# A change to a kernel

A Trainium2 kernel in raw Bass. Each change is traced through the code before it is run; then its result is given, and at the end why.

## The inputs

From the reference program:

~~~python
kernel_name = 'mk_early_fusion_embed_d1_tok_img1024_r4_62ab1b'
~~~

The reference program's inputs, by name, type and shape:

~~~text
x: float32 [16, 256, 64, 2]
x_txt: int32 [16, 128]
L0_tok_log_dt: float32 [256]
L0_tok_inv_A_real: float32 [256, 64]
L0_tok_A_imag: float32 [256, 64]
L0_tok_B_ri: float32 [256, 64, 2]
L0_txt_W: float32 [256, 50257]
L0_txt_b: float32 [256]
L0_attn_w_qkv: float32 [256, 768]
L0_attn_w_out: float32 [256, 256]
L0_attn_b_out: float32 [256]
L0_ffn_router_w: float32 [16, 256]
L0_ffn_router_bias: float32 [16]
L0_ffn_up_proj: float32 [16, 256, 128]
L0_ffn_gate_proj: float32 [16, 256, 128]
L0_ffn_down_proj: float32 [16, 128, 256]
L0_ffn_sh_gate: float32 [256, 256]
L0_ffn_sh_up: float32 [256, 256]
L0_ffn_sh_down: float32 [256, 256]
~~~

## The kernel

This version passes the check below. Parts that the changes do not touch are left out, as marked.

~~~python
import concourse.bass as bass
from concourse import mybir
from contextlib import ExitStack
import math
P = 128
NB = 16
D = 256
NS = 256
N = 64
NT = 128
T = NS + NT
TT = T // P
VOCAB = 50257
NH, DH = 16, 16
QW = 64
MROW = 48
NE = 16
ED = 128
EPS = 1e-5
ROOTS = 12
SPLIT = -4096
LOG2E = 1.4426950408889634
ROUND = 12582912.0
LN2_HI, LN2_LO = 0.693359375, -2.12194440e-4
EXP_TERMS = 7
MAGIC = 1597463007.0
LA = 4
LB = D // LA
HC = 32
NCH = P // HC
SP_TOK = 56
SP_LEAD = 16
TU = 8
TOPK = 2
SLOTS = TT * TOPK
REG = NB * T + P
XROWS = NE * REG + P
NTILE = NB * T * TOPK // P + NE
ROWS_AT = 9
OWN = "DVE works the table out from counts, and none of its values can lie outside"
TG = 4
PAR_STEPS = 30
WT_STEP = PAR_STEPS + 1
POST_STEPS = 23
OUT_STEPS = 3 + 20 + 6 + 2 + 4
LN_STEPS = 20 + 1
F_READS = [1, 1] + [1] * 3 + [3] * 3 + [1, 1, 2, 2] * 3
O_READS = [1] * 13 + [2] + [1] * 4
X_USE, V_USE, QK_USE, SPLIT_USE = 0, 2, 5, 8
NORM_USE, ATT_USE, PROJ_USE, X2_USE, ROUTE_USE, FFN_USE, RANK_USE, DOWN_USE = 0, 3, 5, 8, 10, (11, 14), 13, 16
def reads(uses, u, n):
    return sum(uses[n:u:2])
def val(b, per, c, step=2):
    i, off = b
    return off * per + c if i is None else i * (step * per) + (off * per + c)
def is_batch(b, n):
    return b[0] is None and b[1] == n
def batch_index(b):
    i, off = b
    return off if i is None else i * 2 + off
def half(b, per):
    i, off = b
    return (off // 2 + 1) * per if i is None else i * per + (off // 2 + 1) * per
class Steps:
    def __init__(self, eng, sem, per):
        self.eng, self.sem, self.per = eng, sem, per
    def start(self, b):
        self.b, self.k = b, 0
    def add(self, ins):
        self.k += 1
        ins.then_inc(self.sem, 1)
    def done(self):
        self.eng.wait_ge(self.sem, val(self.b, self.per, self.k))
    def __call__(self, ins):
        self.add(ins)
        self.done()
    def end(self):
        assert self.k == self.per, (self.k, self.per)
def build(nc, x, x_txt, log_dt, inv_A_real, A_imag, B_ri, txt_W, txt_b, w_qkv, w_out, b_out,
# ... lines 80 to 83 left out
    ALU, ACT, AX = mybir.AluOpType, mybir.ActivationFunctionType, mybir.AxisListType
    V, S, PE = nc.vector, nc.scalar, nc.tensor
    ctx = ExitStack()
    with ctx:
        def sb(name, shape, dt=f32):
            return ctx.enter_context(nc.sbuf_tensor(name, shape, dt))
        def sem(name):
            return ctx.enter_context(nc.semaphore(name))
        text_d = nc.dram_tensor("text_d", (NB * NT, D), f32, kind="Internal").ap()
        x_d = nc.dram_tensor("x_d", (XROWS, D), f32, kind="Internal").ap()
        y_d = nc.dram_tensor("y_d", (NTILE * P, D), f32, kind="Internal").ap()
        h2_d = nc.dram_tensor("h2_d", (NB, T, D), f32, kind="Internal").ap()
        kern_d = nc.dram_tensor("kern_d", (P, 2, NB, D), f32, kind="Internal").ap()
# ... lines 97 to 120 left out
        xn = sb("xn", [P, TT, D])
        xnT = sb("xnT", [P, 2, T])
        attn = sb("attn", [P, TT, D])
        attnT = sb("attnT", [P, 2, T])
        h1 = sb("h1", [P, TT, D])
        xn2 = sb("xn2", [P, TT, D])
        xn2T = sb("xn2T", [P, 2, T])
        h2 = sb("h2", [P, TT, D])
        hid = sb("hid", [P, 2, T])
# ... lines 130 to 151 left out
        def take(words, pattern, **kw):
            a = arena[:, at[0]:at[0] + words].rearrange(pattern, **kw)
            at[0] += words
            return a
        with nc.sbuf_tensor("ssm_arena", [P, 32512], f32) as arena:
            xin = take(NB * 2 * 2 * N, "p (c s w) -> p c s w", c=NB, s=2)
            CB = [take(NB * P, "p (c h) -> p c h", c=NB) for _ in range(2)]
            PW = take(9 * 2 * P, "p (k r h) -> p k r h", k=9, r=2)
            VV = [[take(HC * LB, "p (h b) -> p h b", h=HC) for _ in range(2)] for _ in range(2)]
            CC = [[take(HC * NB * LA, "p (h c a) -> p h c a", h=HC, c=NB) for _ in range(2)] for _ in range(2)]
            TM = [take(HC * LB // 2, "p (h b) -> p h b", h=HC) for _ in range(4)]
            KS = [take(512, "p (h b) -> p h b", h=8) for _ in range(3)]
# ... lines 164 to 166 left out
        with ExitStack() as attention:
            st = attention.enter_context(nc.sbuf_tensor("st", [P, TT, 2, NH, QW], f32))
            QT, KT, VP = [], [], []
            for n in range(2):
                QT.append(attention.enter_context(nc.sbuf_tensor(f"QT{n}", [P, 8, T], f32r)))
                KT.append(attention.enter_context(nc.sbuf_tensor(f"KT{n}", [P, NH, T], f32r)))
            for n in range(2):
                VP.append(attention.enter_context(nc.sbuf_tensor(f"VP{n}", [P, TT, NH, 32], f32)))
            EX = attention.enter_context(nc.sbuf_tensor("EX", [P, 6, T], f32))
            OT = attention.enter_context(nc.sbuf_tensor("OT", [P, 4, T], f32))
        arena = ctx.enter_context(nc.sbuf_tensor("moe_arena", [P, 32512], f32))
# ... lines 178 to 204 left out
        bank = [ctx.enter_context(nc.psum_tensor(f"bank{n}", [P, 512], f32)) for n in range(8)]
        BS, BP, BM = bank[0:4], bank[4:6], bank[6:8]
# ... lines 207 to 240 left out
        max_ready = sem("max_ready")
        exp_done = sem("exp_done")
        pv_done = sem("pv_done")
        ot_ready = sem("ot_ready")
        xn2_ready = sem("xn2_ready")
        tanh_done = sem("tanh_done")
        h2_out = sem("h2_out")
        oh_ready = sem("oh_ready")
        pos_ready = sem("pos_ready")
        x_scat = sem("x_scat")
        post_dve = sem("post_dve")
        tab_full = sem("tab_full")
        tails = sem("tails")
        w_exp = sem("w_exp")
        pw_exp = sem("pw_exp")
        x_in = [sem(f"x_in{n}") for n in range(TG)]
        t_full = [sem(f"t_full{n}") for n in range(4)]
        xT_done, th_done, hT_done = sem("xT_done"), sem("th_done"), sem("hT_done")
        sg_done, hd_done, yb_done = sem("sg_done"), sem("hd_done"), sem("yb_done")
        y_out = [sem(f"y_out{n}") for n in range(TG)]
        pr_done = sem("pr_done")
        y_in = [sem(f"y_in{n}") for n in range(TG)]
        h_in = [sem(f"h_in{n}") for n in range(TG)]
        mix1, mix2 = sem("mix1"), sem("mix2")
        passed = {eng: sem(f"passed_{n}") for eng, n in ((nc.sync, "sp"), (nc.gpsimd, "pool"), (nc.vector, "dve"))}
        out_st = [sem(f"out_st{n}") for n in range(TG)]
        def parts_value(part, b, f, o, c):
            if part == "F":
                return c if is_batch(b, 0) else val(b, f + o, c - o)
            return val(b, f + o, c + (f if is_batch(b, NB - 1) else 2 * f))
        def filled(part, b, u):
            return parts_value(part, b, len(F_READS), len(O_READS), u + 1)
        def was_read(part, b, u, n):
            return parts_value(part, b, reads(F_READS, len(F_READS), n), reads(O_READS, len(O_READS), n),
                               reads(F_READS if part == "F" else O_READS, u, n))
        def wait_filled(eng, part, b, u):
            eng.wait_ge(m_full, filled(part, b, u))
        def wait_read(eng, part, b, first, last):
            for u in range(max(first, last - 1), last + 1):
                eng.wait_ge(m_read[u % 2], was_read(part, b, u + 1, u % 2))
        def wait(eng, s, v):
            if not isinstance(v, int) or v > 0:
                eng.wait_ge(s, v)
        def pass_on(eng):
            eng.sem_inc(passed[eng], 1)
        O_AT = {0: ["norm"], 2: ["attnT"], 3: ["proj"], **{4 + n: [f"root-{TT * n + t}" for t in range(TT)]
                for n in range(ROOTS // TT)}, 9: ["xn2T"], 10: ["router", "ffn0"], 12: ["rank", "ffn1"], 14: ["down"]}
        F1_AT = {15: ["xnT", "v-0"], NH: ["v-1", "v-2"]}
        F2_AT = {-1: ["qk-0", "residual"], 1: ["qk-1"], 3: ["qk-2"], **{s: [f"split-{s - 4}"] for s in range(4, 16)}}
        def all_of(*tables):
            return [name for table in tables for names in table.values() for name in names]
        def stage(name):
            kind, _, n = name.partition("-")
            return kind, int(n or 0)
        def in_pairs(batch, eng, peeled=1):
            for off in range(2 * peeled):
                batch((None, off))
            with eng.Fori(peeled, NB // 2 - 1) as i:
                for off in (0, 1):
                    batch((i, off))
            for off in (NB - 2, NB - 1):
                batch((None, off))
        def in_fours(tile, count, eng, behind=0):
            for off in range(TG):
                tile((None, off))
            with eng.Fori(1, count // TG) as i:
                for off in range(TG):
                    tile((i, off))
            for off in range(count, count + behind):
                tile((None, off))
        def earlier(t, n):
            return t[0], t[1] - n
        def index(t):
            i, off = t
            return off if i is None else i * TG + off
        def tv_(t, c):
            return val(t, 1, c, TG)
        def ring(t, c=1):
            i, off = t
            return 16 * c * (off // TG + 1) if i is None else i * (16 * c) + 16 * c * (off // TG + 1)
        def in_range(t, lo, hi):
            return t[0] is not None or lo <= t[1] < hi
        def gather(eng, b, first, count, signal):
            i, off = b
            if first in (0, SP_TOK):
                if not (is_batch(b, 0) or is_batch(b, 1)):
                    eng.wait_ge(signal[off % 2], half((i, off - 2), 16 * (SP_TOK if first == 0 else NT - SP_TOK)))
                    pass_on(eng)
            eng.wait_ge(s_ids, 16)
            with eng.Fori(0, count // TU) as j:
                at_ = [j * TU + (batch_index(b) * NT + first + n) for n in range(TU)]
                _, cols = nc.values_load_multi_w_load_instructions(ids[0:1, bass.ds(at_[0], TU)], [eng.engine], min_val=0, max_val=VOCAB - 1)
                for t, col in zip(at_, cols):
                    eng.dma_start(text_d[bass.ds(t, 1), :], txt_W[:, bass.ds(col, 1)].rearrange("h o -> o h"),
                                  allow_slow_non_contiguous=True).then_inc(signal[off % 2], 16)
        def zero_tails(eng, first):
            _, rows = nc.values_load_multi_w_load_instructions(ends[0:1, first * NE // 2:(first + 1) * NE // 2],
                                                               [eng.engine], min_val=0, max_val=NE * REG - P,
                                                               skip_runtime_bounds_check_because=OWN)
            for r in rows:
                eng.dma_start(x_d[bass.ds(r, P), :], zero).then_inc(tails, 16)
        def store_kernel(act, u):
            act.wait_ge(kern_full, u + 1)
            if u >= 4:
                act.wait_ge(kern_st[u % 4], 16 * (u // 4))
            S.copy(KS[u % 4], bank[u % 8][:, :].rearrange("p (h b) -> p h b", h=8)).then_inc(kern_ev, 1)
            act.wait_ge(kern_ev, u + 1)
            dst = kern_d[8 * u:8 * u + 8, :, :, :].rearrange("h s c (a b) -> (s c a) h b", a=LA)
            act.dma_start(dst, KS[u % 4]).then_inc(kern_st[u % 4], 16)
        def store_out(act, b):
            wait_read(act, "O", b, DOWN_USE, DOWN_USE + 1)
            dst = h2_d[bass.ds(batch_index(b), 1), :, :].rearrange("o (t p) d -> p (o t) d", p=P)
            act.dma_start(dst, h2[:]).then_inc(h2_out, 16)
        block = ctx.enter_context(nc.Block())
        @block.sync
        def _(sp):
# ... lines 357 to 397 left out
            def batch(b):
                gather(sp, b, 0, SP_LEAD, text_sp)
                if is_batch(b, 2):
                    load((None, 0))
                    load((None, 1))
                elif not any(is_batch(b, n) for n in (0, 1, 3)):
                    load((b[0], b[1] - 2))
                gather(sp, b, SP_LEAD, SP_TOK - SP_LEAD, text_sp)
# ... lines 406 to 414 left out
            def tile(t):
                if in_range(t, 0, NTILE):
                    if not in_range(t, 0, TG) or t[0] is not None:
                        sp.wait_ge(t_full[0], tv_(t, 1 - TG))
                    _, (r,) = nc.values_load_multi_w_load_instructions(
                        tab[0:1, bass.ds(index(t), 1)], [sp.engine], min_val=0, max_val=XROWS - P,
                        skip_runtime_bounds_check_because=OWN)
                    sp.dma_start(xb[t[1] % TG], x_d[bass.ds(r, P), :]).then_inc(x_in[t[1] % TG], 16)
            in_fours(tile, NTILE, sp)
            sp.wait_ge(h2_out, 16 * NB)
            def mix(t):
                if t[0] is not None:
                    sp.wait_ge(mix1, tv_(t, 1 - TG))
                sp.dma_start(hb[t[1] % TG], h2_d.rearrange("b t d -> (b t) d")[bass.ds(index(t) * P, P), :])\
                    .then_inc(h_in[t[1] % TG], 16)
# ... lines 430 to 433 left out
        def _(pool):
            pool.wait_ge(s_ids, 16)
            def scatter(b):
                pool.wait_ge(pos_ready, val(b, 1, 1))
                pass_on(pool)
                for j in range(SLOTS):
                    pool.indirect_dma_start(x_d[:, :], bass.IndirectOffsetOnAxis(ap=pos[:, j:j + 1], axis=0),
                                            xn2[:, j // TOPK, :], None).then_inc(x_scat, 16)
            def batch(b):
                gather(pool, b, SP_TOK, NT - SP_TOK, text_pool)
                if not any(is_batch(b, n) for n in range(3)):
                    scatter((b[0], b[1] - 3))
            in_pairs(batch, pool, 2)
# ... lines 447 to 449 left out
            def store(t):
                pool.wait_ge(yb_done, tv_(t, 1))
                pass_on(pool)
                pool.dma_start(y_d[bass.ds(index(t) * P, P), :], yb[t[1] % TG]).then_inc(y_out[t[1] % TG], 16)
# ... lines 454 to 456 left out
            def mix(t):
                pool.wait_ge(pr_done, tv_(t, 1))
                pass_on(pool)
                for k in range(TOPK):
                    pool.indirect_dma_start(ya[t[1] % TG][k], None, y_d[:, :],
                                            bass.IndirectOffsetOnAxis(ap=pr[t[1] % TG][:, k:k + 1], axis=0))\
                        .then_inc(y_in[t[1] % TG], 16)
            in_fours(mix, NB * TT, pool)
        @block.scalar
        def _(act):
# ... lines 467 to 484 left out
            def v_copy(b, t):
                par = b[1] % 2
                u = V_USE + t
                wait_filled(act, "F", b, u)
                if t == 0:
                    wait(act, pv_done, val(b, NH, -NH))
                S.copy(VP[par][:, t, :, 0:DH], BM[u % 2][:, 0:D].rearrange("p (h d) -> p h d", h=NH))\
                    .then_inc(m_read[u % 2], 1)
            def f_stage(b, name):
                par = b[1] % 2
                kind, t = stage(name)
                if kind == "xnT":
                    transposed(b, "F", X_USE, xnT)
                elif kind == "v":
                    v_copy(b, t)
                elif kind == "split":
                    u = SPLIT_USE + t
                    cols = slice(t // 4 * P, (t // 4 + 1) * P)
                    n = t % 2
                    wait_filled(act, "F", b, u)
                    if t % 4 < 2:
                        S.copy(QT[par][:, 4 * n:4 * n + 4, cols],
                               BM[n][:, :].rearrange("p (c q) -> p c q", c=4)).then_inc(m_read[n], 1)
                    else:
                        for odd in range(2):
                            rows = slice(64 * odd, 64 * odd + 64)
                            S.copy(KT[par][rows, 8 * n + odd:8 * n + 8:2, cols],
                                   BM[n][rows, :].rearrange("p (c q) -> p c q", c=4)).then_inc(m_read[n], 1)
            def transposed(b, part, u, dst):
                for k in range(2):
                    wait_filled(act, part, b, u + k)
                    S.copy(dst[:, k, :], BM[(u + k) % 2][:, 0:T]).then_inc(m_read[(u + k) % 2], 1)
            def o_stage(b, name):
                if name == "attnT":
                    transposed(b, "O", ATT_USE, attnT)
                elif name == "xn2T":
                    act.wait_ge(stat_ready, val(b, 2, 2))
                    wait(act, x_scat, val(b, 16 * SLOTS, 0))
                    for t in range(TT):
                        S.activation(xn2[:, t, :], h1[:, t, :], ACT.Identity, scale=factor[:, t:t + 1],
                                     bias=shift[:, t:t + 1]).then_inc(xn2_ready, 1)
                    transposed(b, "O", X2_USE, xn2T)
                elif name in ("ffn0", "ffn1"):
                    u = FFN_USE[int(name[-1])]
                    wait_filled(act, "O", b, u)
                    S.activation(tg, BM[u % 2][:, 0:T], ACT.Tanh, scale=0.5).then_inc(tanh_done, 1)
            def h1_half(b, o_b, f_b):
                for s in range(NH):
                    for name in O_AT.get(s, []) if o_b else []:
                        o_stage(o_b, name)
                    for name in F1_AT.get(s, []) if f_b else []:
                        f_stage(f_b, name)
                act.wait_ge(a_full, val(b, 49, 49))
                S.copy(mxT[:, :], BS[0][:, 0:T]).then_inc(mxt_done, 1)
                if o_b:
                    store_out(act, o_b)
                for name in F1_AT[NH] if f_b else []:
                    f_stage(f_b, name)
            def h2_half(b, f_b):
                for name in F2_AT[-1] if f_b else []:
                    f_stage(f_b, name)
                for s in range(NH):
                    for t in range(TT):
                        u = TT * s + t
                        act.wait_ge(b_full, val(b, 48, u + 1))
                        wait(act, pv_done, val(b, NH, s - 1))
                        S.activation(EX[:, u % 6, :], BS[u % 4][:, 0:T], ACT.Exp).then_inc(exp_done, 1)
                    for name in F2_AT.get(s, []) if f_b else []:
                        f_stage(f_b, name)
            act.wait_ge(presets, 7)
            for name in all_of(F1_AT, F2_AT):
                f_stage((None, 0), name)
            def batch(b):
                i, off = b
                if is_batch(b, NB - 1):
                    for n, w in enumerate((gate_proj, up_proj)):
                        for k in range(2):
                            dst = wgu[:, k, :].rearrange("p (e n m) -> p e n m", e=NE, n=2)[:, :, n, :]
                            act.dma_start(dst, w[:, k * P:(k + 1) * P, :].rearrange("e p m -> p e m")).then_inc(w_exp, 16)
                    act.dma_start(wdn.rearrange("p (e d) -> p e d", e=NE),
                                  down_proj.rearrange("e p d -> p e d")).then_inc(w_exp, 16)
                h1_half(b, None if is_batch(b, 0) else (i, off - 1),
                        None if is_batch(b, NB - 1) else (i, off + 1))
                h2_half(b, None if is_batch(b, NB - 1) else (i, off + 1))
            in_pairs(batch, act)
            for name in all_of(O_AT):
                o_stage((None, NB - 1), name)
            store_out(act, (None, NB - 1))
            act.wait_ge(post_dve, 2)
            S.activation(pw[:, :, 1], pw[:, :, 0], ACT.Exp).then_inc(pw_exp, 1)
            act.wait_ge(post_dve, POST_STEPS)
            act.wait_ge(x_scat, 16 * SLOTS * NB)
            zero_tails(act, 1)
            act.wait_ge(tab_full, 1)
            S.copy(tab[:, :], bank[0][0:1, 0:2 * P]).then_inc(pw_exp, 1)
            def tile(t):
                n = t[1] % 2
                if in_range(t, 0, NTILE):
                    act.wait_ge(t_full[0], tv_(t, 1))
                    S.copy(xT[n].rearrange("p k t -> p (k t)"), bank[n][:, 0:D]).then_inc(xT_done, 1)
                s = earlier(t, 1)
                if in_range(s, 0, NTILE):
                    act.wait_ge(t_full[1], tv_(s, 1))
# ... lines 588 to 593 left out
            def mix(t):
                act.wait_ge(mix2, tv_(t, 1))
                dst = out.rearrange("b t d -> (b t) d")[bass.ds(index(t) * P, P), :]
                act.dma_start(dst, ob[t[1] % TG]).then_inc(out_st[t[1] % TG], 16)
            in_fours(mix, NB * TT, act)
        @block.vector
        def _(dve):
# ... lines 601 to 603 left out
            def cmul(step, re, im, ur, ui, fr, fi, tmp, neg=False):
                step.add(V.tensor_tensor(tmp[0], ur, fr, ALU.mult))
                step.add(V.tensor_tensor(tmp[1], ui, fi, ALU.mult))
                step.add(V.tensor_tensor(tmp[2], ur, fi, ALU.mult))
                step(V.tensor_tensor(tmp[3], ui, fr, ALU.mult))
                step.add(V.tensor_tensor(re, tmp[0], tmp[1], ALU.subtract))
                if neg:
                    step(V.scalar_tensor_tensor(im, tmp[2], -1.0, tmp[3], ALU.mult, ALU.subtract))
                else:
                    step(V.tensor_tensor(im, tmp[2], tmp[3], ALU.add))
# ... lines 614 to 712 left out
            def moments(step, src):
                for t in range(TT):
                    step.add(V.bn_stats(bst[:, t, :], src[:, t, :]))
                step.done()
                step.add(V.memset(nwt[:, :, :], 0.0))
                for t in range(TT):
                    step.add(V.bn_aggr(mv[:, t, :], bst[:, t, :]))
                step.done()
            def root(step, k):
                step.done()
                if k == 0:
# ... lines 724 to 735 left out
            def rope(b, t):
# ... lines 737 to 766 left out
                if t == TT - 1:
                    ro.end()
            def f_stage(b, name):
                par = b[1] % 2
                kind, t = stage(name)
                if kind == "rows":
                    ln.start(b)
                    g = gbuf[par]
                    dve.wait_ge(rows_in[par], half(b, 32))
                    ln(V.tensor_tensor(g[:, 2, :], g[:, 2, :], btxt[:], ALU.add))
                    moments(ln, g)
                    for k in range(ROOTS):
                        root(ln, k)
                    ln.done()
                    for t in range(TT):
                        V.tensor_scalar(xn[:, t, :], g[:, t, :], mv[:, t, 0:1], y[:, t:t + 1],
                                        ALU.subtract, ALU.mult).then_inc(xn_ready, 1)
                    ln.end()
                elif kind == "residual":
                    V.tensor_tensor(hres[par][:], gbuf[par][:], bout[:].unsqueeze(1).to_broadcast([P, TT, D]), ALU.add)\
                        .then_inc(g_used, 1)
                elif kind == "qk":
                    rope(b, t)
            def o_stage(b, name):
                par = b[1] % 2
                if name == "norm":
                    ou.start(b)
                    for t in range(TT):
# ... lines 795 to 798 left out
                        V.tensor_tensor(attn[:, t, :].rearrange("p (h d) -> p h d", h=NH), o4[:, :, 0:DH],
                                        rs[:, t, :].unsqueeze(2).to_broadcast([P, NH, DH]), ALU.mult)\
                            .then_inc(m_read[u % 2], 1)
                elif name == "proj":
                    for t in range(TT):
                        u = PROJ_USE + t
# ... lines 805 to 808 left out
                    moments(ou, h1)
                elif name.startswith("root"):
                    k = stage(name)[1]
                    root(ou, k)
                    if k == ROOTS - 1:
                        ou.done()
                        V.scalar_tensor_tensor(shift[:], mv[:, :, 0], -1.0, y, ALU.mult, ALU.mult)\
                            .then_inc(stat_ready, 1)
                        V.tensor_copy(factor[:], y).then_inc(stat_ready, 1)
                elif name == "router":
                    u = ROUTE_USE
                    wait_filled(dve, "O", b, u)
# ... lines 821 to 839 left out
                    V.tensor_copy(ohb[:, 0:SLOTS, :], oh[:]).then_inc(oh_ready, 1)
                elif name == "rank":
                    u = RANK_USE
                    ps = BM[u % 2][:, 0:(SLOTS + 1) * NE].rearrange("p (j e) -> p j e", e=NE)
                    wait_filled(dve, "O", b, u)
                    r0 = was_read("O", b, u, u % 2)
                    V.tensor_tensor(rk[:], ps[:, 0:SLOTS, :], cum[:, :].unsqueeze(1).to_broadcast([P, SLOTS, NE]),
                                    ALU.add).then_inc(m_read[u % 2], 1)
                    dve.wait_ge(m_read[u % 2], r0 + 1)
                    V.tensor_tensor(cum[:, :], ps[:, SLOTS, :], cum[:, :], ALU.add).then_inc(m_read[u % 2], 1)
                    wait_read(dve, "O", b, u, u)
                    ou(V.tensor_tensor(rk[:], rk[:], oh[:], ALU.mult))
                    ou(V.tensor_reduce(posf[:], rk[:], AX.X, ALU.add))
                    ou.add(V.tensor_copy(pos_all[:, bass.ds(batch_index(b) * SLOTS, SLOTS)], posf[:]))
                    ou.add(V.tensor_copy(ef_all[:, bass.ds(batch_index(b) * SLOTS, SLOTS)], ef[:]))
                    V.tensor_copy(pos[:], posf[:]).then_inc(pos_ready, 1)
                    dve.wait_ge(pos_ready, val(b, 1, 1))
                    ou.done()
                    ou.end()
                elif name in ("ffn0", "ffn1"):
                    e = int(name[-1])
                    u = FFN_USE[e]
                    dve.wait_ge(tanh_done, val(b, 2, e + 1))
                    V.scalar_tensor_tensor(tu, tg, 1.0, BM[u % 2][:, 0:T], ALU.add, ALU.mult)\
                        .then_inc(m_read[u % 2], 1)
                    wait_read(dve, "O", b, u, u)
                    wait_filled(dve, "O", b, u + 1)
                    V.scalar_tensor_tensor(hid[:, e, :], tu, 0.5, BM[(u + 1) % 2][:, 0:T], ALU.mult, ALU.mult)\
                        .then_inc(m_read[(u + 1) % 2], 1)
                    wait_read(dve, "O", b, u + 1, u + 1)
                elif name == "down":
                    wait(dve, h2_out, val(b, 16, 0))
                    for n, tiles in enumerate(((0, 2), (2, 3))):
                        u = DOWN_USE + n
                        wait_filled(dve, "O", b, u)
                        lo, hi = tiles
                        V.tensor_tensor(h2[:, lo:hi, :],
                                        BM[u % 2][:, 0:(hi - lo) * D].rearrange("p (t d) -> p t d", d=D),
                                        h1[:, lo:hi, :], ALU.add).then_inc(m_read[u % 2], 1)
            def h1_half(b, o_b, f_b):
                wait(dve, mxt_done, val(b, 1, 0))
                for s in range(NH):
                    for t in range(TT):
                        u = TT * s + t
                        dve.wait_ge(a_full, val(b, 49, u + 1))
                        V.tensor_reduce(mx[:, t, 1, s:s + 1], BS[u % 4][:, 0:T], AX.X, ALU.max)\
                            .then_inc(a_read, 1)
                        if o_b and 4 <= s < 4 + ROOTS // TT:
                            o_stage(o_b, O_AT[s][t])
                    for name in O_AT.get(s, []) if o_b else []:
                        if not name.startswith("root"):
                            o_stage(o_b, name)
                    for name in F1_AT.get(s, []) if f_b else []:
                        f_stage(f_b, name)
                dve.wait_ge(a_read, val(b, 49, 48))
                V.tensor_scalar(mx[:, :, 1, :], mx[:, :, 1, :], -1.0, None, ALU.mult).then_inc(a_read, 1)
                dve.wait_ge(a_read, val(b, 49, 49))
                V.tensor_scalar(mx[:, :, 0, :].bitcast(i32), mx[:, :, 1, :].bitcast(i32), SPLIT, None,
                                ALU.bitwise_and).then_inc(max_ready, 1)
                dve.wait_ge(max_ready, val(b, 2, 1))
                V.tensor_tensor(mx[:, :, 1, :], mx[:, :, 1, :], mx[:, :, 0, :], ALU.subtract).then_inc(max_ready, 1)
                for name in F1_AT[NH] if f_b else []:
                    f_stage(f_b, name)
            def h2_half(b, f_b, rows_b):
                for name in F2_AT[-1] if f_b else []:
                    f_stage(f_b, name)
                for s in range(NH):
                    for name in F2_AT.get(s, []) if f_b else []:
                        f_stage(f_b, name)
                    if s % 4 == 1 and s > 1:
                        ot_copy(b, s // 4 - 1)
                    if s == ROWS_AT and rows_b:
                        f_stage(rows_b, "rows")
                ot_copy(b, 3)
            def ot_copy(b, g):
                dve.wait_ge(pv_done, val(b, NH, 4 * g + 4))
                V.tensor_copy(OT[:, g, :], BP[g % 2][:, 0:T]).then_inc(ot_ready, 1)
            f_stage((None, 0), "rows")
            V.memset(KT[1][:, :, :].bitcast(f32), 0.0).then_inc(presets, 1)
            for name in all_of(F1_AT, F2_AT):
                f_stage((None, 0), name)
            f_stage((None, 1), "rows")
            def batch(b):
                i, off = b
                h1_half(b, None if is_batch(b, 0) else (i, off - 1),
                        None if is_batch(b, NB - 1) else (i, off + 1))
                h2_half(b, None if is_batch(b, NB - 1) else (i, off + 1),
                        None if is_batch(b, NB - 2) or is_batch(b, NB - 1) else (i, off + 2))
            in_pairs(batch, dve)
            for name in all_of(O_AT):
                o_stage((None, NB - 1), name)
            po = Steps(dve, post_dve, 10**6)
            po.start((None, 0))
            po.add(V.memset(zero, 0.0))
            po(V.tensor_tensor(pw[:, :, 0], topv[:, :, 1], topv[:, :, 0], ALU.subtract))
            f = [rk[:, n, :] for n in range(SLOTS)]
            g = [oh[:, n, :] for n in range(SLOTS)]
            one = [posf[:, n:n + 1] for n in range(SLOTS)]
            last, tiles_, tend, tbeg, first = cum[:, :], f[0], f[1], f[2], f[3]
            po.add(V.tensor_copy(ends[:], last))
            po.add(V.tensor_copy(ef[:, 0:1], erow[:, 2, 0:1]))
            po(V.tensor_tensor(f[4], last, erow[:, 1, :], ALU.subtract))
            it = lg[:, 0, :].bitcast(i32)
            po(V.tensor_scalar(it, f[4], float(P - 1), None, ALU.add))
            po(V.tensor_scalar(it, it, P.bit_length() - 1, None, ALU.logical_shift_right))
            po(V.tensor_copy(tiles_, it))
            po(V.tensor_tensor_scan(tend, erow[:, 3, :], tiles_, 0.0, ALU.mult, ALU.add))
            po(V.tensor_tensor(tbeg, tend, tiles_, ALU.subtract))
            t_ = ef[:, 0:1]
            po.add(V.tensor_scalar(g[0], tbeg, t_, None, ALU.is_le))
            po.add(V.tensor_scalar(g[1], tend, t_, None, ALU.is_le))
            po(V.scalar_tensor_tensor(first, tbeg, -float(P), erow[:, 1, :], ALU.mult, ALU.add))
            po(V.tensor_tensor(g[2], g[0], g[1], ALU.subtract))
            po.add(V.tensor_tensor(g[3], g[2], first, ALU.mult))
            po.add(V.tensor_tensor(g[4], g[2], erow[:, 0, :], ALU.mult))
            po(V.tensor_reduce(one[0], g[2], AX.X, ALU.add))
            po.add(V.tensor_reduce(one[1], g[3], AX.X, ALU.add))
            po.add(V.tensor_reduce(tabc[:, 1:2], g[4], AX.X, ALU.add))
            po.add(V.tensor_scalar(one[2], one[0], t_, float(P), ALU.mult, ALU.mult))
            po(V.tensor_scalar(one[3], one[0], -1.0, 1.0, ALU.mult, ALU.add))
            po(V.tensor_tensor(one[1], one[1], one[2], ALU.add))
            po.add(V.scalar_tensor_tensor(tabc[:, 0:1], one[3], float(NE * REG), one[1], ALU.mult, ALU.add))
            po.done()
            assert po.k == POST_STEPS, po.k
            shp = [P, NB * SLOTS, NE]
            po(V.tensor_tensor(ohall, erow[:, 0:1, :].to_broadcast(shp), ef_all[:].unsqueeze(2).to_broadcast(shp), ALU.is_equal))
            po(V.tensor_tensor(ohall, ohall, first.unsqueeze(1).to_broadcast(shp), ALU.mult))
            po(V.tensor_reduce(ef_all[:], ohall, AX.X, ALU.add))
            po(V.tensor_tensor(posy.bitcast(u32), pos_all[:], ef_all[:], ALU.subtract))
            dve.wait_ge(pw_exp, 1)
            po(V.tensor_scalar(pw[:, :, 0], pw[:, :, 1], 1.0, None, ALU.add))
            po(V.reciprocal(pw[:, :, 0], pw[:, :, 0]))
            po(V.tensor_tensor(pw[:, :, 1], pw[:, :, 1], pw[:, :, 0], ALU.mult))
            def tile(t):
                s = earlier(t, 1)
                n = s[1] % 2
                if in_range(s, 0, NTILE):
# ... lines 977 to 983 left out
                if in_range(s, 0, NTILE):
                    dve.wait_ge(t_full[3], tv_(s, 1))
                    if not in_range(s, 0, TG) or s[0] is not None:
                        dve.wait_ge(y_out[s[1] % TG], ring(earlier(s, TG)))
                    V.tensor_copy(yb[s[1] % TG], bank[6 + n][:, 0:D]).then_inc(yb_done, 1)
            in_fours(tile, NTILE, dve, 3)
            def rows(t):
                V.tensor_copy(pr[t[1] % TG][:], posy.bitcast(u32)[:, bass.ds(index(t) * TOPK, TOPK)]).then_inc(pr_done, 1)
            def mix(t):
                n, c = t[1] % TG, index(t)
                dve.wait_ge(h_in[n], ring(t))
                dve.wait_ge(y_in[n], ring(t, TOPK))
                V.scalar_tensor_tensor(hb2[n], ya[n][0], pw[:, bass.ds(c, 1), 0], hb[n], ALU.mult, ALU.add)\
                    .then_inc(mix1, 1)
                dve.wait_ge(mix1, tv_(t, 1))
                if t[0] is not None or t[1] >= TG:
                    dve.wait_ge(out_st[n], ring(earlier(t, TG)))
                V.scalar_tensor_tensor(ob[n], ya[n][1], pw[:, bass.ds(c, 1), 1], hb2[n], ALU.mult, ALU.add)\
                    .then_inc(mix2, 1)
            def turn(t):
                s = earlier(t, TG - 1)
                if t[0] is not None or t[1] >= TG:
                    dve.wait_ge(mix2, tv_(t, 1 - TG))
                if in_range(t, 0, NB * TT):
                    rows(t)
                if in_range(s, 0, NB * TT):
                    mix(s)
            in_fours(turn, NB * TT, dve, TG - 1)
        @block.tensor
        def _(pe):
# ... lines 1014 to 1061 left out
            def m_bank(part, b, u):
                wait(pe, m_read[u % 2], was_read(part, b, u, u % 2))
                return BM[u % 2]
            def rows_transposed(part, b, u, src):
                for k in range(2):
                    ps = m_bank(part, b, u + k)
                    for n in range(TT):
                        ins = PE.transpose(ps[:, n * P:(n + 1) * P], src[:, n, k * P:(k + 1) * P], ident[:])
                    ins.then_inc(m_full, 1)
            def f_stage(b, name):
                par = b[1] % 2
                kind, t = stage(name)
                if kind == "xnT":
                    pe.wait_ge(xn_ready, val(b, TT, TT))
                    rows_transposed("F", b, X_USE, xn)
                elif kind in ("v", "qk"):
                    wait_read(pe, "F", b, X_USE, X_USE + 1)
                    lo, hi = (0, 2 * D) if kind == "qk" else (2 * D, 3 * D)
                    ps = m_bank("F", b, (QK_USE if kind == "qk" else V_USE) + t)
                    for k in range(2):
                        ins = PE.matmul(ps[:, 0:hi - lo], xnT[:, k, t * P:(t + 1) * P], wqkv[:, k, lo:hi],
                                        start=(k == 0), stop=(k == 1))
                    ins.then_inc(m_full, 1)
                elif kind == "split":
                    tile, s, n = t // 4, t // 2 % 2, t % 2
                    pe.wait_ge(st_ready, val(b, 2 * TT, 2 * tile + 2))
                    ps = m_bank("F", b, SPLIT_USE + t)
                    for c in range(4):
                        src = st[:, tile, s, 8 * n + 2 * c:8 * n + 2 * c + 2, :].rearrange("p h w -> p (h w)")
                        ins = PE.transpose(ps[:, c * P:(c + 1) * P], src, ident[:])
                    ins.then_inc(m_full, 1)
            def o_stage(b, name):
                if name == "norm":
                    pe.wait_ge(ot_ready, val(b, 4, 4))
                    for t in range(TT):
                        ps = m_bank("O", b, NORM_USE + t)
                        for g in range(4):
                            ins = PE.transpose(ps[:, g * P:(g + 1) * P], OT[:, g, t * P:(t + 1) * P], ident[:])
                        ins.then_inc(m_full, 1)
                elif name == "attnT":
                    wait_read(pe, "O", b, NORM_USE, NORM_USE + 2)
                    rows_transposed("O", b, ATT_USE, attn)
                elif name == "proj":
                    wait_read(pe, "O", b, ATT_USE, ATT_USE + 1)
                    for t in range(TT):
                        ps = m_bank("O", b, PROJ_USE + t)
                        for k in range(2):
                            ins = PE.matmul(ps[:, 0:D], attnT[:, k, t * P:(t + 1) * P], wout[:, k, :],
                                            start=(k == 0), stop=(k == 1))
                        ins.then_inc(m_full, 1)
                elif name == "xn2T":
                    pe.wait_ge(xn2_ready, val(b, TT, TT))
                    rows_transposed("O", b, X2_USE, xn2)
                elif name == "router":
                    wait_read(pe, "O", b, X2_USE, X2_USE + 1)
                    ps = m_bank("O", b, ROUTE_USE)
                    for t in range(TT):
                        for k in range(2):
                            ins = PE.matmul(ps[:, t * NE:(t + 1) * NE], xn2T[:, k, t * P:(t + 1) * P], rw_t[:, k, :],
                                            start=(k == 0), stop=(k == 1))
                    ins.then_inc(m_full, 1)
                elif name == "rank":
                    pe.wait_ge(oh_ready, val(b, 2, 2))
                    ps = m_bank("O", b, RANK_USE)
                    PE.matmul(ps[:, 0:(SLOTS + 1) * NE], pfx_b[:, 0, :], ohb[:, :, :].rearrange("p j e -> p (j e)"),
                              start=True, stop=False)
                    for n in range(1, SLOTS + 1):
                        ins = PE.matmul(ps[:, n * NE:(SLOTS + 1) * NE], pfx_b[:, 1, :],
                                        ohb[:, 0:SLOTS + 1 - n, :].rearrange("p j e -> p (j e)"),
                                        start=False, stop=(n == SLOTS))
                    ins.then_inc(m_full, 1)
                elif name in ("ffn0", "ffn1"):
                    e = int(name[-1])
                    for n, w in enumerate((shg_t, shu_t)):
                        ps = m_bank("O", b, FFN_USE[e] + n)
                        for k in range(2):
                            ins = PE.matmul(ps[:, 0:T], w[:, k, e * P:(e + 1) * P], xn2T[:, k, :],
                                            start=(k == 0), stop=(k == 1))
                        ins.then_inc(m_full, 1)
                elif name == "down":
                    wait_read(pe, "O", b, FFN_USE[0] + 1, FFN_USE[1] + 1)
                    for t in range(TT):
                        if t != 1:
                            ps = m_bank("O", b, DOWN_USE + t // 2)
                        for k in range(2):
                            ins = PE.matmul(ps[:, (t % 2) * D:(t % 2 + 1) * D], hid[:, k, t * P:(t + 1) * P],
                                            shd_t[:, k, :], start=(k == 0), stop=(k == 1))
                        if t:
                            ins.then_inc(m_full, 1)
            def h1_half(b, o_b, f_b):
                par = b[1] % 2
                wait_read(pe, "F", b, SPLIT_USE, len(F_READS) - 1)
                for s in range(NH):
                    for t in range(TT):
                        u = TT * s + t
                        if u < 4:
                            wait(pe, exp_done, val(b, 48, u - 3))
                        else:
                            pe.wait_ge(a_read, val(b, 49, u - 3))
                        PE.matmul(BS[u % 4][:, 0:T], QT[par][:, s // 2, t * P:(t + 1) * P],
                                  KT[par][:, s, :], start=True, stop=True).then_inc(a_full, 1)
                    for name in O_AT.get(s, []) if o_b else []:
                        o_stage(o_b, name)
                    for name in F1_AT.get(s, []) if f_b else []:
                        f_stage(f_b, name)
                for name in F1_AT[NH] if f_b else []:
                    f_stage(f_b, name)
                pe.wait_ge(max_ready, val(b, 2, 2))
                for t in range(TT):
                    ins = PE.transpose(BS[0][:, t * P:(t + 1) * P],
                                       mx[:, t, :, :].rearrange("p n h -> p (n h)"), ident[:])
                ins.then_inc(a_full, 1)
            def h2_half(b, f_b):
                par = b[1] % 2
                def pv(h, t):
                    g, j = h // 4, h % 4
                    if j == 0 and t == 0:
                        wait(pe, ot_ready, val(b, 4, g - 1))
                    pe.wait_ge(exp_done, val(b, 48, TT * h + t + 1))
                    ins = PE.matmul(BP[g % 2][32 * j:32 * j + 32, 0:T], VP[par][:, t, h, :],
                                    EX[:, (TT * h + t) % 6, :], start=(t == 0), stop=(t == TT - 1),
                                    tile_position=(0, 32 * j))
                    if t == TT - 1:
                        ins.then_inc(pv_done, 1)
                for name in F2_AT[-1] if f_b else []:
                    f_stage(f_b, name)
                pe.wait_ge(mxt_done, val(b, 1, 1))
                for s in range(NH):
                    for t in range(TT):
                        u = TT * s + t
                        if u >= 4:
                            pe.wait_ge(exp_done, val(b, 48, u - 3))
                        PE.matmul(BS[u % 4][:, 0:T], KT[par][:, s, t * P:(t + 1) * P],
                                  QT[par][:, s // 2, :], start=True, stop=False)
                        PE.matmul(BS[u % 4][:, 0:T], pick[:, s:s + 1].to_broadcast([P, P]), mxT[:, :],
                                  start=False, stop=True).then_inc(b_full, 1)
                        if s:
                            pv(s - 1, t)
                    for name in F2_AT.get(s, []) if f_b else []:
                        f_stage(f_b, name)
                for t in range(TT):
                    pv(NH - 1, t)
            for name in all_of(F1_AT, F2_AT):
                f_stage((None, 0), name)
            def batch(b):
                i, off = b
                h1_half(b, None if is_batch(b, 0) else (i, off - 1),
                        None if is_batch(b, NB - 1) else (i, off + 1))
                h2_half(b, None if is_batch(b, NB - 1) else (i, off + 1))
            in_pairs(batch, pe)
            for name in all_of(O_AT):
                o_stage((None, NB - 1), name)
            pe.wait_ge(post_dve, POST_STEPS)
            for n in range(2):
# ... lines 1216 to 1220 left out
            def tile(t):
                n = t[1] % 2
                if in_range(t, 0, NTILE):
                    pe.wait_ge(x_in[t[1] % TG], ring(t))
                    if t[0] is not None or t[1] >= 2:
                        pe.wait_ge(xT_done, tv_(t, -1))
                    for k in range(2):
                        ins = PE.transpose(bank[n][:, k * P:(k + 1) * P], xb[t[1] % TG][:, k * P:(k + 1) * P], ident[:])
                    ins.then_inc(t_full[0], 1)
                if t[1] % TG == 0:
                    first = index(t) - 3 if t[0] is not None or t[1] else 0
                    last = min(t[1] + TG - 1, NTILE) if t[0] is None else None
                    count = TG + 2 if last is None else last - first
                    _, found = nc.values_load_multi_w_load_instructions(
                        tab[0:1, bass.ds(first + P, count)], [pe.engine], min_val=0, max_val=NE - 1,
                        skip_runtime_bounds_check_because=OWN)
                    base = -3 if t[0] is not None or t[1] else 0
                    experts.clear()
                    experts.update({t[1] + base + k: e for k, e in enumerate(found)})
                s = earlier(t, 1)
                n = s[1] % 2
                if in_range(s, 0, NTILE):
                    e = experts[s[1]]
                    pe.wait_ge(xT_done, tv_(s, 1))
                    if s[0] is not None or s[1] >= 2:
                        pe.wait_ge(hd_done, tv_(s, -1))
                    for k in range(2):
# ... lines 1248 to 1252 left out
                if in_range(s, 0, NTILE):
                    pe.wait_ge(hd_done, tv_(s, 1))
                    if s[0] is not None or s[1] >= 2:
                        pe.wait_ge(hT_done, tv_(s, -1))
                    PE.transpose(bank[4 + n][:, 0:P], hd[n], ident[:]).then_inc(t_full[2], 1)
                s = earlier(t, 3)
                n = s[1] % 2
                if in_range(s, 0, NTILE):
                    e = experts[s[1]]
                    pe.wait_ge(hT_done, tv_(s, 1))
                    if s[0] is not None or s[1] >= 2:
                        pe.wait_ge(yb_done, tv_(s, -1))
                    PE.matmul(bank[6 + n][:, 0:D], hT[n], wdn[:, bass.ds(e * D, D)], start=True, stop=True)\
# ... lines 1266 to 1275 left out
    def tiles(a):
        a = (a[:, None, :] * scale).reshape(TT, P, 2, DH)
        return np.ascontiguousarray(a.transpose(1, 0, 2, 3), dtype=np.float32)
# ... lines 1279 to 1283 left out
_INS = ['x', 'x_txt', 'L0_tok_log_dt', 'L0_tok_inv_A_real', 'L0_tok_A_imag', 'L0_tok_B_ri', 'L0_txt_W', 'L0_txt_b',
# ... lines 1285 to 1287 left out
def kernel(**inputs):
# ... lines 1289 to 1293 left out
    for name, a in [(n, inputs[n]) for n in _INS] + list(zip(("rope_cos", "rope_sin", "identity", "prefix", "expert_rows"), constants())):
        a = np.ascontiguousarray(a)
        arrays[f"in_{name}_dram"] = a
        args.append(nc.dram_tensor(f"in_{name}_dram", a.shape, mybir.dt.from_np(a.dtype), kind="ExternalInput").ap())
    out = nc.dram_tensor("out_dram", (NB, T, D), mybir.dt.float32, kind="ExternalOutput").ap()
# ... lines 1299 to 1302 left out
~~~

## The check

Each version is built for the chip and then run in the instruction-level simulator with its race detector on. The run must end, and the outputs must be finite and agree with the reference within bounds. A version can fail by a data race, a semaphore race, a deadlock, NaN or inf, wrong values, a read of memory that it has not written, or a refusal by the build. The simulator fills memory that was never written with NaN and refuses most reads of bytes that still belong to an earlier tile.

## Change 1, to the kernel above

~~~diff
--- before.py
+++ after.py
@@ -283,9 +283,10 @@
                 eng.wait_ge(s, v)
         def pass_on(eng):
             eng.sem_inc(passed[eng], 1)
-        O_AT = {0: ["norm"], 2: ["attnT"], 3: ["proj"], **{4 + n: [f"root-{TT * n + t}" for t in range(TT)]
-                for n in range(ROOTS // TT)}, 9: ["xn2T"], 10: ["router", "ffn0"], 12: ["rank", "ffn1"], 14: ["down"]}
-        F1_AT = {15: ["xnT", "v-0"], NH: ["v-1", "v-2"]}
+        O_AT = {0: ["norm"], 1: ["attnT"], 2: ["proj"], 9: ["xn2T"], 10: ["router", "ffn0"], 11: ["rank"],
+                12: ["ffn1"], 13: ["down"]}
+        ROOT_AT = 3
+        F1_AT = {13: ["xnT"], 14: ["v-0", "v-1"], 15: ["v-2"]}
         F2_AT = {-1: ["qk-0", "residual"], 1: ["qk-1"], 3: ["qk-2"], **{s: [f"split-{s - 4}"] for s in range(4, 16)}}
         def all_of(*tables):
             return [name for table in tables for names in table.values() for name in names]
@@ -538,8 +539,6 @@
                 S.copy(mxT[:, :], BS[0][:, 0:T]).then_inc(mxt_done, 1)
                 if o_b:
                     store_out(act, o_b)
-                for name in F1_AT[NH] if f_b else []:
-                    f_stage(f_b, name)
             def h2_half(b, f_b):
                 for name in F2_AT[-1] if f_b else []:
                     f_stage(f_b, name)
@@ -884,11 +883,10 @@
                         dve.wait_ge(a_full, val(b, 49, u + 1))
                         V.tensor_reduce(mx[:, t, 1, s:s + 1], BS[u % 4][:, 0:T], AX.X, ALU.max)\
                             .then_inc(a_read, 1)
-                        if o_b and 4 <= s < 4 + ROOTS // TT:
-                            o_stage(o_b, O_AT[s][t])
+                        if o_b and ROOT_AT <= s < ROOT_AT + ROOTS // TT:
+                            o_stage(o_b, f"root-{TT * (s - ROOT_AT) + t}")
                     for name in O_AT.get(s, []) if o_b else []:
-                        if not name.startswith("root"):
-                            o_stage(o_b, name)
+                        o_stage(o_b, name)
                     for name in F1_AT.get(s, []) if f_b else []:
                         f_stage(f_b, name)
                 dve.wait_ge(a_read, val(b, 49, 48))
@@ -898,8 +896,6 @@
                                 ALU.bitwise_and).then_inc(max_ready, 1)
                 dve.wait_ge(max_ready, val(b, 2, 1))
                 V.tensor_tensor(mx[:, :, 1, :], mx[:, :, 1, :], mx[:, :, 0, :], ALU.subtract).then_inc(max_ready, 1)
-                for name in F1_AT[NH] if f_b else []:
-                    f_stage(f_b, name)
             def h2_half(b, f_b, rows_b):
                 for name in F2_AT[-1] if f_b else []:
                     f_stage(f_b, name)
@@ -928,6 +924,9 @@
             in_pairs(batch, dve)
             for name in all_of(O_AT):
                 o_stage((None, NB - 1), name)
+                if name == "proj":
+                    for k in range(ROOTS):
+                        o_stage((None, NB - 1), f"root-{k}")
             po = Steps(dve, post_dve, 10**6)
             po.start((None, 0))
             po.add(V.memset(zero, 0.0))
@@ -1164,8 +1163,6 @@
                         o_stage(o_b, name)
                     for name in F1_AT.get(s, []) if f_b else []:
                         f_stage(f_b, name)
-                for name in F1_AT[NH] if f_b else []:
-                    f_stage(f_b, name)
                 pe.wait_ge(max_ready, val(b, 2, 2))
                 for t in range(TT):
                     ins = PE.transpose(BS[0][:, t * P:(t + 1) * P],
~~~

### Trace

1. The diff, hunk by hunk.
- `O_AT`: norm stays at 0; attnT 2→1, proj 3→2, rank 12→11, ffn1 stays at 12, down 14→13. Root names leave the table, and `ROOT_AT = 3` appears. `F1_AT`: xnT at 13, v-0 and v-1 at 14, v-2 at 15; the key `NH` disappears. Touched by order: BM banks, `m_full`, `m_read`, xnT, VP, attnT, h1, h2, hid.
- ScalarE `h1_half`: the trailing `F1_AT[NH]` loop goes.
- VectorE `h1_half`: roots are called by a computed name; the `startswith` filter goes.
- VectorE `h1_half`, end: the `F1_AT[NH]` loop goes.
- VectorE tail after `in_pairs`: twelve roots are called after "proj".
- TensorE `h1_half`: the `F1_AT[NH]` loop goes, before the `max_ready` wait.

2. Table order against use numbers. Walking `O_AT` gives norm 0-2, attnT 3-4, proj 5-7, xn2T 8-9, router 10, ffn0 11-12, rank 13, ffn1 14-15, down 16-17: still ascending. F gives xnT 0-1, v 2-4, then qk 5-7 and splits 8-19. `parts_value` needs all of O(b-1) before F(b+1) within batch b. At s=13 both "down" and "xnT" run; on TensorE, ScalarE and VectorE the `O_AT.get(s, [])` loop stands before the `F1_AT.get(s, [])` loop. So O ends at use 17 before F starts at use 0. With f = 20 and o = 18, O(0) begins at `m_full` 40 (F(0), F(1)) and ends at 58; F(2)'s first is val(2, 38, 1-18) = 59. The numbering agrees.

3. Does a missing key raise an error? The three `F1_AT[NH]` subscripts printed are all removed; `F1_AT.get(s, [])` accepts absence. `F2_AT[-1]` remains. In `all_of(F1_AT, F2_AT)` the order is still xnT, v-0, v-1, v-2, qk-0, residual, so the prologue is unchanged.

4. Roots on VectorE. `ROOTS // TT` = 4, so s = 3..6. First trip: s=3, t=0 gives root-0; s=4, t=1 gives root-4; last: s=6, t=2 gives root-11. "proj" with its `moments(ou, h1)` runs at the end of s=2, one step before root-0, the same distance as before (3, then 4). `stage("root-11")` yields 11, so `stat_ready` gets its two increments at s=6. ScalarE's xn2T waits `stat_ready` at s=9. VectorE needs only `a_full` up to 21 for s=6, which TensorE issues before its s=9 stage. No cycle there. Is any root lost or doubled? The inner loop is the only caller in the batches, since `O_AT` no longer holds roots. For batch 15 the tail calls proj, then roots 0-11, then attnless names xn2T, router onward. ScalarE and TensorE never acted on root names in their `o_stage`. The `ou` step count is the same 35, so `ou.end()` holds as far as the printed lines show; the bodies of root and proj are partly left out and unchanged.

5. Could the earlier attnT and proj meet missing data? TensorE at s=1 runs `wait_read(pe, "O", b, NORM_USE, NORM_USE + 2)`; VectorE produces those increments in "norm" at s=0, needing only the three fills from TensorE at s=0. VectorE reaches norm after reductions u=0..2, already issued. The banks alternate 0,1,0, with use 2 waiting for use 0's read. ScalarE copies attnT at its s=1; TensorE's proj at s=2 has `wait_read(pe, "O", b, ATT_USE, ATT_USE + 1)`. VectorE's proj consumes at s=2 after u=6..8. hres for batch b-1 was written in the second half of batch b-2, so nothing new is read.

6. rank directly after router and ffn0. TensorE at s=11 waits `oh_ready` val(b,2,2); VectorE sets both (one printed) in router at s=10, without depending on anything TensorE issues after s=10's ffn0. Rank is use 13, bank 1: `m_bank` needs use 11's read, VectorE's first ffn0 instruction, which waits for `tanh_done` from ScalarE's ffn0 at s=10. ScalarE waits for fill 11, issued at s=10. Does TensorE block at use 12 first? Bank 0 needs router's read, from VectorE, available. Closed. VectorE's rank then runs at s=11, its own s=11 scores already issued by TensorE ahead of the rank matmuls.

7. ffn1 at s=12: use 14 on bank 0 needs use 12 read; use 15 on bank 1 needs rank's two reads, `O_READS[13] = 2`. VectorE performs both at s=11. ScalarE's overwrite of `tg` follows fill 14, which follows VectorE's use-12 instruction; that instruction comes after `wait_read(dve, "O", b, u, u)` on the read of `tg`. Ordered.

8. down at s=13. TensorE waits the reads of uses 14 and 15 (`range(max(12, 14), 16)`), so hid is complete. h1 is still intact: proj of the next batch is later on VectorE, which first waits for fills that TensorE makes only after down's reads of uses 16 and 17.

9. xnT at s=13. Batch 5, say: F(6) use 0 on bank 0 waits for down's use 16 read, use 1 on bank 1 for use 17. VectorE does both at s=13 after u=39..41, which TensorE issued before its own down. So TensorE stalls a while, and progress is assured. `xn_ready` val(6,3,3) = 21 was reached by "rows" in batch 4's second half. For batch 0, rows of batch 1 come from the explicit `f_stage((None, 1), "rows")` before the loop. Does rows of batch b+2 overwrite xn too soon? It runs at s=9 of the second half after `ot_copy`, which waits `pv_done`, hence after TensorE's earlier xnT transposes; the move makes those reads earlier still.

10. Is xnT overwritten while old readers run? ScalarE's copy waits for the new fill; TensorE issued the old qk matmuls before the transposes, and matmuls complete in program order by the Trainium skill's TensorE page (Matmul & The Clock Gate). Closed.

11. v stages. TensorE at s=14: v-0 waits both xnT copies, uses bank 0 after use 0's read; v-1 uses bank 1 after use 1's read; v-2 at s=15 uses bank 0 after v-0's copy. ScalarE copies at 14, 14, 15 with no intervening wait in that half except fills. The riskier point: VP[par] is now written wholly during first-half scores. Parity of b+1 equals that of b-1; `wait(act, pv_done, val(b, NH, -NH))` with f_b = b+1 asks for 16·b, meaning every product of batches 0..b-1 is complete. Those were issued before batch b's first half on TensorE, so no cycle and no overwrite. Batch b reads the other parity.

12. Tail of the first half. ScalarE waits `a_full` 49, copies mxT, then `store_out` waits the reads of uses 16 and 17. `m_read` has meanwhile grown by xnT and v copies. Can those substitute for VectorE's increments? ScalarE's xnT increments follow fills that TensorE made only after both down reads (step 9), so every increment is chained and the threshold cannot be met falsely. The removed blocks on VectorE did nothing: its `f_stage` has no branch for v. On TensorE the removed loop carried its v waits, which moved with the stages; the `max_ready` wait stays. qk-0 in the second half uses bank 1 after v-1's copy and `m_bank` still asks.

13. Last batch: f_b is None, so F1 is skipped, O(14) runs, `store_out` follows; the tail runs O(15). `parts_value` uses f instead of 2f for NB-1, unchanged. The left-out lines of kernel, load, constants and tile are not judged.

14. Weighing: order of uses, bank handoffs and progress all close. The riskiest new access is the earlier VP copy together with F fills right behind down; the `pv_done` wait in `v_copy` and `m_bank`'s `m_read` wait close it. The forecast is that the version passes.

Verdict before the run: it passes the check (chance of passing: 91 in 100).

### Result

The version passed the check.

## Why change 1 passed

A near version deadlocked:

~~~text
DeadlockException: Deadlock detected!
simulate(): machine quiescent with 55 timeline(s) still parked — deadlock:
  core 0 I-10943: parked on SemWait { wait: SyncWait { sync_type: semaphore, id: 135, ant_name: Some("m_read1"), wait_mode: sem_ge_imm, wait_value: Some(37), wait_reg: None }, receive_overhead_ns: 29 }
  core 0 I-1464
~~~

From that version to this one (the hunks that bear on the fault; 3 others are left out):

~~~diff
--- before.py
+++ after.py
@@ -284,8 +284,8 @@
         def pass_on(eng):
             eng.sem_inc(passed[eng], 1)
-        O_AT = {0: ["norm"], 2: ["attnT"], 3: ["proj"], 9: ["xn2T"], 10: ["router", "ffn0"], 12: ["rank", "ffn1"], 14: ["down"]}
-        D_AT = {0: ["norm"], 4: ["proj"], 11: ["router", "ffn0"], 13: ["rank", "ffn1"], 15: ["down"]}
-        ROOT_AT = 5
-        F1_AT = {15: ["xnT", "v-0"], NH: ["v-1", "v-2"]}
+        O_AT = {0: ["norm"], 1: ["attnT"], 2: ["proj"], 9: ["xn2T"], 10: ["router", "ffn0"], 11: ["rank"],
+                12: ["ffn1"], 13: ["down"]}
+        ROOT_AT = 3
+        F1_AT = {13: ["xnT"], 14: ["v-0", "v-1"], 15: ["v-2"]}
         F2_AT = {-1: ["qk-0", "residual"], 1: ["qk-1"], 3: ["qk-2"], **{s: [f"split-{s - 4}"] for s in range(4, 16)}}
         def all_of(*tables):
@@ -890,5 +886,5 @@
                         if o_b and ROOT_AT <= s < ROOT_AT + ROOTS // TT:
                             o_stage(o_b, f"root-{TT * (s - ROOT_AT) + t}")
-                    for name in D_AT.get(s, []) if o_b else []:
+                    for name in O_AT.get(s, []) if o_b else []:
                         o_stage(o_b, name)
                     for name in F1_AT.get(s, []) if f_b else []:
~~~

It holds because TensorE, ScalarE and VectorE all walk the same `O_AT`. TensorE's proj needs three fills (uses 5, 6, 7) on two banks, so use 7 stops in `m_bank` until VectorE has read use 5. VectorE reduces in order and gets to its proj only after that step's scores. With `2: ["proj"]` and `for name in O_AT.get(s, []) if o_b else []:`, it needs `a_full` for u=6..8, which TensorE issued before its own proj.

The near version gave VectorE its own table: `3: ["proj"]` in `O_AT`, `4: ["proj"]` in `D_AT`. In batch 1 TensorE stops at s=3 on use 7. VectorE must first reduce u=12..14, which TensorE issues only at s=4: a cycle.

The message fits in numbers. Bank-1 reads are 17 for F and 10 for O. Use 7 of batch 0 waits for 2·17 + 3 = 37 on `m_read1`, the printed wait value. That the parked instruction is TensorE's is likely; the message does not name its engine.

The rule, from the code: a TensorE stage that reuses, inside one step, a bank that VectorE must read first needs that read placed no later than the same step, where VectorE's next step first reduces scores that TensorE has yet to issue. By the same count, `11: ["router", "ffn0"]` and `13: ["rank", "ffn1"]` would also block, at uses 12 and 15 (not run).

On a chip. No chip run of this version is shown, and a pass in the simulator leaves that open.

The trace in hindsight. The forecast was right. Steps 5 to 9 decided it, by following bank handoffs against the scores VectorE still needs. Step 5 states that proj is consumed "at s=2 after u=6..8" but leaves use 7's wait on use 5 unspoken, the very place where the near version stuck.

Step 11 is false in "no intervening wait in that half except fills": `v_copy` also waits on `pv_done` at t=0, as that step later says. Step 12 is false in "only after both down reads": use 0's fill waits only for use 16's read on bank 0, and use 1's for use 17's on bank 1. Each semaphore is still chained. Step 7's "both at s=11" holds only for rank's two reads: use 12's read comes in ffn0 at s=10.

Steps 4 and 6 lean on left-out lines for the root and proj bodies and the first `oh_ready` increment; the pass settles these for the simulator.

To carry over. When stages move between steps of in-order engines that share two PSUM banks, count the fills a stage makes. Where it reuses a bank, check that the reader can run before the producer's next scores are needed.
